# A change to a kernel

A Trainium2 kernel in Tile. Each change is traced through the code before it is run; then its result is given, and at the end why.

## The inputs

From the reference program:

~~~python
kernel_name = 'mk_adaln_d2_jaxref_r8_933be4'
~~~

The reference program's inputs, by name, type and shape:

~~~text
L0_attn_x: float32 [4, 1024, 128]
L0_attn_Wq: float32 [128, 128]
L0_attn_bq: float32 [128]
L0_attn_Wk: float32 [128, 128]
L0_attn_bk: float32 [128]
L0_attn_Wv: float32 [128, 128]
L0_attn_bv: float32 [128]
L0_attn_Wo: float32 [128, 128]
L0_attn_bo: float32 [128]
L0_ffn_gate_w: float32 [16, 128]
L0_ffn_gate_bias: float32 [16]
L0_ffn_w1: float32 [16, 64, 128]
L0_ffn_w2: float32 [16, 128, 64]
L0_ffn_w3: float32 [16, 64, 128]
L0_ffn_ws1: float32 [64, 128]
L0_ffn_ws2: float32 [128, 64]
L0_ffn_ws3: float32 [64, 128]
L0_c: float32 [4, 128]
L0_wmod: float32 [128, 768]
L1_attn_w_qkv: float32 [384, 128]
L1_attn_w_out: float32 [128, 128]
L1_ffn_wqkv: float32 [2, 128, 1536]
L1_ffn_q_scale: float32 [2, 64]
L1_ffn_k_scale: float32 [2, 64]
L1_ffn_wo: float32 [2, 512, 128]
L1_ffn_ln_g: float32 [2, 128]
L1_ffn_ln_b: float32 [2, 128]
L1_ffn_w1: float32 [2, 128, 682]
L1_ffn_b1: float32 [2, 682]
L1_ffn_w2: float32 [2, 341, 128]
L1_ffn_b2: float32 [2, 128]
L1_c: float32 [4, 128]
L1_wmod: float32 [128, 768]
~~~

## The kernel

This version passes the check below. Parts that the changes do not touch are left out, as marked.

~~~python
from contextlib import ExitStack
import numpy as np
import concourse.bass as bass
import concourse.tile as tile
from concourse import mybir
from concourse._compat import with_exitstack
from concourse.masks import make_identity
F32 = mybir.dt.float32
BF16 = mybir.dt.bfloat16
AF = mybir.ActivationFunctionType
ALU = mybir.AluOpType
AX = mybir.AxisListType
PSUM = bass.MemoryType.PSUM
P = 128
B, N, D = 4, 1024, 128
NT = N // P
BLK = 512
NB = N // BLK
NEG = -1.0e30
H0 = 16
E, INTER, TOPK, NG, TOPG = 16, 64, 4, 4, 2
PREFIX = 16
HEADS, DH, DEPTH = 8, 64, 2
# ... lines 24 to 29 stand in the diff
    for u in units:
        live.append(u)
        live = [x for x in live if next(x, u) is None]
    while live:
        live = [x for x in live if next(x, live) is None]
@with_exitstack
def adaln_blocks(ctx: ExitStack, tc: tile.TileContext, a: dict, out: bass.AP):
    nc = tc.nc
    pe, act, dve, pool = nc.tensor, nc.scalar, nc.vector, nc.gpsimd
    cp = ctx.enter_context(tc.tile_pool(name="const", bufs=1))
    res = ctx.enter_context(tc.tile_pool(name="res", bufs=1))
    def const(name, shape, dtype=F32):
        return cp.tile(shape, dtype, tag=name, name=name)
    def const0(name, shape):
        return c0.tile(shape, F32, tag=name, name=name)
    def bc(ap, shape):
        return ap.unsqueeze(len(ap.shape)).to_broadcast(shape)
    hp = ctx.enter_context(tc.tile_pool(name="hT", bufs=1))
    ctx0 = ctx.enter_context(ExitStack())
    c0 = ctx0.enter_context(tc.tile_pool(name="const0", bufs=1))
    xp = ctx0.enter_context(tc.tile_pool(name="xin", bufs=2))
    xin = []
    def load_x(b):
        t = xp.tile([P, NT, D], F32, tag="xin", name=f"xin{b}")
        nc.sync.dma_start(out=t, in_=a["x"][b * N : (b + 1) * N, :].rearrange("(t p) d -> p t d", p=P))
        xin.append(t)
    load_x(0)
    cT = const("cT", [P, 2, B])
    nc.scalar.dma_start(out=cT, in_=a["cT"])
    wmod = const0("wmod", [P, 2, 6 * D])
    nc.scalar.dma_start(out=wmod, in_=a["wmod"])
    wqv = const0("wqv", [P, 2, D])
    nc.scalar.dma_start(out=wqv, in_=a["wqv"])
    rows = const("rows", [P, R_END])
    nc.scalar.dma_start(out=rows, in_=a["rows"].partition_broadcast(P))
    cols = const("cols", [P, V_END])
# ... lines 66 to 82 stand in the diff
    pool.memset(ones, 1.0)
    eps = const("eps", [P, 1])
    pool.memset(eps, 1e-5)
    xT = [res.tile([P, N], F32, tag=f"xT{b}", name=f"xT{b}") for b in range(B)]
    mods = []
    with tc.tile_pool(name="modps", bufs=2, space=PSUM) as mp:
        sc = const("sc", [P, 2, B])
        act.activation(sc, cT, AF.Silu)
        for blk in range(2):
            ps = mp.tile([P, 6, B], F32, tag="mod", name=f"modps{blk}")
            for j in range(6):
                pe.matmul(ps[:, j, :], lhsT=wmod[:, blk, j * D : (j + 1) * D], rhs=sc[:, blk, :], start=True, stop=True)
            m = const(f"mod{blk}", [P, 6, B])
            dve.tensor_copy(m, ps)
            for j in (1, 4):
                dve.tensor_scalar(m[:, j, :], m[:, j, :], 1.0, None, ALU.add)
            for j in (2, 5):
                sgn = cp.tile([P, B], F32, tag=f"sgn{blk}{j}", name=f"sgn{blk}{j}")
                dve.tensor_scalar(sgn, m[:, j, :], 0.0, 2.0, ALU.is_ge, ALU.mult)
                mag = cp.tile([P, B], F32, tag=f"mag{blk}{j}", name=f"mag{blk}{j}")
                dve.tensor_scalar(mag, m[:, j, :], -1.0, None, ALU.mult)
                dve.tensor_tensor(mag, mag, m[:, j, :], ALU.max)
                dve.tensor_scalar(mag, mag, 0.25, None, ALU.max)
                dve.scalar_tensor_tensor(m[:, j, :], sgn, -1.0, mag, ALU.add, ALU.mult)
            mods.append(m)
    def layernorm(pp, wp, src, dst, scale, bias, name):
# ... lines 109 to 111 left out
        dve.tensor_tensor(xc, src, mean, ALU.subtract)
# ... lines 113 to 119 left out
        act.activation(sd, var[:, 0:4], AF.Sqrt, bias=eps)
# ... lines 121 to 128 left out
        act.activation(dst, xc, AF.Identity, bias=bias, scale=scale)
    def ln_all(src, jscale, jbias, m, pp, wp, name, before=None):
        hs = [hp.tile([P, N], F32, tag=f"hT{b}", name=f"{name}{b}") for b in range(B)]
# ... lines 132 to 141 left out
        return hs
    m = mods[0]
    with tc.tile_pool(name="p0", bufs=4, space=PSUM) as pp, tc.tile_pool(name="w0", bufs=3) as wp:
        def to_features(b, k):
            if k == 0 and b + 2 < B:
                load_x(b + 2)
            tp = pp.tile([P, BLK], F32, tag="tr", name=f"xtr_{b}_{k}")
            for i in range(4):
                pe.transpose(tp[:, i * P : (i + 1) * P], xin[b][:, 4 * k + i, :], ident)
            dve.tensor_copy(xT[b][:, k * BLK : (k + 1) * BLK], tp)
        hT = ln_all(xT, 1, 0, m, pp, wp, "h0", to_features)
# ... lines 153 to 160 left out
    w2 = const0("w2", [P, E // 2, D])
# ... lines 162 to 164 left out
    ws2 = const0("ws2", [INTER, D])
    nc.sync.dma_start(out=ws2, in_=a["ws2"])
    wqkv1 = const("wqkv1", [P, 3, D])
    nc.scalar.dma_start(out=wqkv1, in_=a["wqkv1"])
    wout1 = const("wout1", [P, D])
    nc.scalar.dma_start(out=wout1, in_=a["wout1"])
    tab = const("tab", [P, 2, NT, 2, DH])
    nc.sync.dma_start(out=tab, in_=a["tab"])
    wl = []
    for l in range(DEPTH):
        w = [const(f"wqkv_{l}", [P, 3, HEADS * DH]), const(f"wo_{l}", [P, 4, D]), const(f"w1_{l}", [P, 2 * HID]), const(f"w2_{l}", [P, 3, D])]
        nc.sync.dma_start(out=w[0], in_=a["wqkv"][l].rearrange("p (i c) -> p i c", i=3))
        nc.sync.dma_start(out=w[1], in_=a["wo"][l].rearrange("(c p) d -> p c d", p=P))
        nc.sync.dma_start(out=w[2], in_=a["mw1"][l])
# ... lines 179 to 191 stand in the diff
        tc.tile_pool(name="p1b", bufs=2, space=PSUM) as pmid,
        tc.tile_pool(name="p1c", bufs=2, space=PSUM) as pctx,
        tc.tile_pool(name="w1a", bufs=3) as wp,
    ):
        gabo = const("gabo", [P, B])
        dve.tensor_scalar(gabo, m[:, 2, :], cols[:, V_BO : V_BO + 1], None, ALU.mult)
        def linear(b, k, qT, cps):
            nm = f"{b}_{k}"
            ps = pqv.tile([P, 4, 2, D], F32, tag="qv", name=f"qv_{nm}")
            for i in range(4):
                t = 4 * k + i
                pe.matmul(ps[:, i, :, :], lhsT=hT[b][:, t * P : (t + 1) * P], rhs=wqv, start=True, stop=True)
            q = wp.tile([P, 4, D], F32, tag="q", name=f"q_{nm}")
            dve.tensor_tensor(q, ps[:, :, 0, :], rows[:, R_BQ : R_BQ + D].unsqueeze(1).to_broadcast([P, 4, D]), ALU.add)
            v = wp.tile([P, 4, D + 1], F32, tag="v", name=f"v_{nm}")
            pool.memset(v[:, :, D : D + 1], 1.0)
            dve.tensor_tensor(v[:, :, 0:D], ps[:, :, 1, :], rows[:, R_BV : R_BV + D].unsqueeze(1).to_broadcast([P, 4, D]), ALU.add)
            qg = q.rearrange("p i (h e) -> p (i h) e", e=8)
            red = wp.tile([P, 4 * H0], F32, tag="red", name=f"red_{nm}")
            dve.tensor_reduce(red, qg, AX.X, ALU.max)
            pool.tensor_tensor(qg, qg, bc(red, [P, 4 * H0, 8]), ALU.subtract)
            act.activation(q, q, AF.Exp)
            yield
            sm = wp.tile([P, 4 * H0], F32, tag="sm", name=f"sm_{nm}")
            dve.tensor_reduce(sm, qg, AX.X, ALU.add)
            dve.reciprocal(sm, sm)
            dve.scalar_tensor_tensor(qg, qg, s_attn, bc(sm, [P, 4 * H0, 8]), ALU.mult, ALU.mult)
            ek = wp.tile([P, 4, D], F32, tag="ek", name=f"ek_{nm}")
            act.activation(ek, q, AF.Exp)
            yield
            tp = pmid.tile([P, BLK], F32, tag="mid", name=f"qtr_{nm}")
            for i in range(4):
                pe.transpose(tp[:, i * P : (i + 1) * P], q[:, i, :], ident)
            act.copy(qT[:, k * BLK : (k + 1) * BLK], tp)
# ... lines 226 to 229 left out
            rs = wp.tile([P, 1], F32, tag="rs", name=f"rs_{b}")
# ... lines 231 to 235 left out
            tp = pmid.tile([P, BLK], F32, tag="mid", name=f"cxtr_{b}")
# ... lines 237 to 240 left out
            mps = pmid.tile([P, BLK], F32, tag="mid", name=f"mps_{b}")
# ... lines 242 to 247 left out
                ops = pmid.tile([P, BLK], F32, tag="mid", name=f"o0_{b}_{n}")
# ... lines 249 to 259 left out
    with tc.tile_pool(name="p2", bufs=4, space=PSUM) as pp, tc.tile_pool(name="w2a", bufs=3) as wp:
        hT = ln_all(xT, 4, 3, m, pp, wp, "h1")
    with (
        tc.tile_pool(name="p3", bufs=1, space=PSUM) as pgate,
        tc.tile_pool(name="p4", bufs=2, space=PSUM) as pp,
        tc.tile_pool(name="p4y", bufs=1, space=PSUM) as py,
        tc.tile_pool(name="w3", bufs=2) as wr,
        tc.tile_pool(name="w4", bufs=3) as wp,
    ):
# ... lines 269 to 284 left out
        def route(b):
# ... lines 286 to 294 left out
            kg = rank(gm, NG, triG, f"g{b}")
# ... lines 296 to 298 left out
            sg = sb.rearrange("p t (g e) -> p (t g) e", g=NG)
# ... lines 300 to 306 left out
        def experts(b, k, c, y):
            s = slice(k * BLK, (k + 1) * BLK)
            nm = f"{b}_{k}_{c}"
# ... lines 310 to 312 left out
            wb = ws13[:, 1, :] if shared else w3[:, c * P : (c + 1) * P]
            h1 = pp.tile([P, BLK], F32, tag="h1", name=f"h1_{nm}")
            pe.matmul(h1[:r], lhsT=wa, rhs=hT[b][:, s], start=True, stop=True)
            h3 = pp.tile([P, BLK], F32, tag="h3", name=f"h3_{nm}")
            pe.matmul(h3[:r], lhsT=wb, rhs=hT[b][:, s], start=True, stop=True)
            u = wp.tile([P, BLK], F32, tag="u", name=f"u_{nm}")
            act.activation(u[:r], h1[:r], AF.Silu)
            g = wp.tile([P, BLK], F32, tag="g", name=f"g_{nm}")
            dve.tensor_tensor(g[:r], u[:r], h3[:r], ALU.mult)
            if not shared:
                ce = wp.tile([P, 4, 2, INTER], F32, tag="ce", name=f"ce_{nm}")
                w = combs[b][:, 4 * k : 4 * k + 4, 2 * c : 2 * c + 2]
                pool.tensor_copy(ce, bc(w, [P, 4, 2, INTER]))
                cw = pp.tile([P, BLK], F32, tag="cw", name=f"cw_{nm}")
                for i in range(4):
                    pe.transpose(cw[:, i * P : (i + 1) * P], ce[:, i, :, :].rearrange("p j e -> p (j e)"), ident)
                dve.tensor_tensor(g, g, cw, ALU.mult)
            yield
            pe.matmul(y, lhsT=ws2 if shared else w2[:, c, :], rhs=g[:r], start=(c == 0), stop=shared)
            if shared:
                dve.scalar_tensor_tensor(xT[b][:, s], y, m[:, 5, b : b + 1], xT[b][:, s], ALU.mult, ALU.add)
        def expert_units():
            route(0)
            for b in range(B):
                for k in range(NB):
                    if k == NB - 1 and b + 1 < B:
                        route(b + 1)
                    y = py.tile([P, BLK], F32, tag="y", name=f"y_{b}_{k}")
                    for c in range(E // 2 + 1):
                        yield experts(b, k, c, y)
        staggered(expert_units())
    ctx0.close()
    m = mods[1]
# ... lines 346 to 472 stand in the diff
        h = wp.tile([P, N], F32, tag="hs", name=f"hs_{nm}")
        pool.memset(h[64:128, 0:1], 0.0)
        dve.tensor_copy(h[0:64, :], yT[b][0:64, :])
        dve.tensor_copy(h[64:128, 1:N], yT[b][64:128, 0 : N - 1])
        return h
    for l in range(DEPTH):
        wqkv, wo, w1l, w2l = wl[l]
        with (
            tc.tile_pool(name=f"p8s{l}", bufs=3, space=PSUM) as pscore,
            tc.tile_pool(name=f"p8m{l}", bufs=5, space=PSUM) as pmid,
            tc.tile_pool(name=f"w8t{l}", bufs=1) as wt,
            tc.tile_pool(name=f"w8r{l}", bufs=6) as ring,
            tc.tile_pool(name=f"w8{l}", bufs=2) as wp,
        ):
            ab = wt.tile([P, 2, NT, 2, DH], F32, tag="ab", name=f"ab_{l}")
            qk0 = R_QK + l * 2 * DH
            f = "p t w e -> p t (w e)"
            pool.tensor_tensor(
                ab[:, 0].rearrange(f), tab[:, 0].rearrange(f), rows[:, qk0 : qk0 + 2 * DH].unsqueeze(1).to_broadcast([P, NT, 2 * DH]), ALU.mult
            )
            for w in range(2):
                for half in range(2):
                    to, of = slice(32 * half, 32 * half + 32), qk0 + w * DH + 32 - 32 * half
                    pool.tensor_tensor(
                        ab[:, 1, :, w, to], tab[:, 1, :, w, to], rows[:, of : of + 32].unsqueeze(1).to_broadcast([P, NT, 32]), ALU.mult
                    )
            kept = {}
            def project(b, t, w, hs):
                nt = f"{l}_{b}_{t}_{w}"
                ps = pmid.tile([P, BLK], F32, tag="mid", name=f"qk_{nt}")
                pe.matmul(ps, lhsT=hs[:, t * P : (t + 1) * P], rhs=wqkv[:, w, :], start=True, stop=True)
# ... lines 504 to 507 left out
                dve.tensor_reduce(rn, sq, AX.X, ALU.add)
                dve.tensor_scalar(rn, rn, 1.0e-24, None, ALU.max)
                act.activation(rn, rn, AF.Sqrt)
                dve.reciprocal(rn, rn)
                qn = wp.tile([P, HEADS, DH], F32, tag="qn", name=f"qn_{nt}", bufs=4)
                dve.tensor_tensor(qn, ph, bc(rn, [P, HEADS, DH]), ALU.mult)
                rb = wp.tile([P, HEADS, DH], F32, tag="rb", name=f"rb_{nt}", bufs=3)
                for half in range(2):
                    to, of = slice(32 * half, 32 * half + 32), slice(32 - 32 * half, 64 - 32 * half)
                    sin = ab[:, 1, t, w, to].unsqueeze(1).to_broadcast([P, HEADS, 32])
                    pool.tensor_tensor(rb[:, :, to], qn[:, :, of], sin, ALU.mult)
                dve.tensor_tensor(qn, qn, ab[:, 0, t, w, :].unsqueeze(1).to_broadcast([P, HEADS, DH]), ALU.mult)
                qf, rf = qn.rearrange("p h e -> p (h e)"), rb.rearrange("p h e -> p (h e)")
                pool.tensor_tensor(qf, qf, rf, ALU.add)
                yield
                yield
                tp = pmid.tile([P, BLK], F32, tag="mid", name=f"qktr_{nt}")
                for i in range(4):
                    pe.transpose(tp[:, i * P : (i + 1) * P], qf[:, i * P : (i + 1) * P], ident)
                o = ring.tile([P, 4, P], F32, tag=f"qk{w}", name=f"qkT_{nt}")
                act.copy(o.rearrange("p i q -> p (i q)"), tp)
                kept[b, t, w] = o
            def values(b, t, hs):
                nt = f"{l}_{b}_{t}"
                ps = pmid.tile([P, BLK], F32, tag="mid", name=f"v_{nt}")
                pe.matmul(ps, lhsT=hs[:, t * P : (t + 1) * P], rhs=wqkv[:, 2, :], start=True, stop=True)
                v = ring.tile([P, HEADS, DH + 1], F32, tag="v", name=f"vs_{nt}")
                pool.memset(v[:, :, DH : DH + 1], 1.0)
                act.copy(v[:, :, 0:DH], ps.rearrange("p (h e) -> p h e", e=DH))
                ve = ring.tile([P, HEADS, DH + 1], F32, tag="ve", name=f"ve_{nt}")
                pool.tensor_copy(ve[0:64], v[0:64])
                if t == 0:
                    pool.memset(ve[64:128], 0.0)
                else:
                    pool.tensor_copy(ve[64:128], kept[b, t - 1, "v"][64:128])
                kept[b, t, "v"], kept[b, t, "ve"] = v, ve
                yield
            def attend(b, t, j):
                nt = f"{l}_{b}_{t}_{j}"
# ... lines 547 to 553 stand in the diff
                    pe.matmul(S[0:64, h, 0:64], lhsT=q[rw, h, 0:64], rhs=k[rw, h, 0:64], start=False, stop=last and t == 0)
                    if t > 0:
                        kb = kept[b, t - 1, 1]
                        pe.matmul(S[0:64, h, 64:128], lhsT=q[rw, h, 0:64], rhs=kb[rw, h, 64:128], start=False, stop=last)
                    pe.matmul(S[64:128, h, :], lhsT=q[rw, h, 64:128], rhs=k[rw, h, :], start=False, stop=last)
                nmx = wp.tile([P, 4], F32, tag="nmx", name=f"nmx_{nt}", bufs=4)
                dve.tensor_reduce(nmx, S, AX.X, ALU.max)
                dve.tensor_scalar(nmx, nmx, -8.0, None, ALU.mult)
                pr = wp.tile([P, 4, P], F32, tag="pr", name=f"pr_{nt}", bufs=3)
                for h in range(4):
                    act.activation(pr[:, h, :], S[:, h, :], AF.Exp, bias=nmx[:, h : h + 1], scale=8.0)
                yield
                yield
                tp = pmid.tile([P, BLK], F32, tag="mid", name=f"ptr_{nt}")
                for h in range(4):
                    pe.transpose(tp[:, h * P : (h + 1) * P], pr[:, h, :], ident)
                pt = wp.tile([P, 4, P], F32, tag="pt", name=f"pt_{nt}", bufs=3)
                dve.tensor_copy(pt.rearrange("p h q -> p (h q)"), tp)
                yield
                yield
                o = pmid.tile([P, BLK], F32, tag="mid", name=f"o_{nt}")
                o = o[:, 0 : 4 * (DH + 1)].rearrange("p (h e) -> p h e", e=DH + 1)
                for h in range(4):
                    for half, vv in ((0, kept[b, t, "ve"]), (1, kept[b, t, "v"])):
                        qs = slice(64 * half, 64 * half + 64)
                        pe.matmul(o[qs, h, :], lhsT=pt[:, h, qs], rhs=vv[:, 2 * h + j, :], start=True, stop=True)
                rs = wp.tile([P, 4, 1], F32, tag="rs", name=f"rs_{nt}", bufs=4)
                dve.reciprocal(rs, o[:, :, DH : DH + 1])
                if j == 0:
                    kept[b, t, "o"] = wp.tile([P, 4, 2, DH], F32, tag="on", name=f"on_{nt}", bufs=3)
                on = kept[b, t, "o"]
                dve.tensor_tensor(on[:, :, j, :], o[:, :, 0:DH], rs.to_broadcast([P, 4, DH]), ALU.mult)
# ... lines 586 to 588 left out
                tp = pmid.tile([P, BLK], F32, tag="mid", name=f"otr_{nt}")
                for i in range(4):
                    pe.transpose(tp[:, i * P : (i + 1) * P], on[:, i, :, :].rearrange("p j e -> p (j e)"), ident)
                i = t % 4
                if i == 0:
                    kept[b, "os"] = wp.tile([P, 4, BLK], F32, tag="os", name=f"os_{nt}")
                os = kept[b, "os"]
# ... lines 596 to 600 left out
                yp = pmid.tile([P, BLK], F32, tag="mid", name=f"yp_{nt}")
# ... lines 602 to 604 left out
            def local_units():
                ahead = 3
                hs = None
                for n in range(B * NT + ahead):
                    b, t = divmod(n, NT)
                    if b < B:
                        if t == 0:
                            hs = shifted(wp, b, f"a{l}_{b}")
# ... lines 613 to 620 left out
        with (
            tc.tile_pool(name=f"p9l{l}", bufs=2, space=PSUM) as pp,
            tc.tile_pool(name=f"p9{l}", bufs=2, space=PSUM) as pag,
            tc.tile_pool(name=f"w9h{l}", bufs=1) as whn,
            tc.tile_pool(name=f"w9{l}", bufs=3) as wp,
        ):
            hn = [whn.tile([P, N], F32, tag=f"hn{b}", name=f"hn{l}_{b}") for b in range(B)]
            def norm_units():
                for b in range(B):
                    hs = shifted(wp, b, f"m{l}_{b}")
# ... lines 631 to 634 left out
            def mlp(b, k, j, r, y):
                s = slice(k * BLK, (k + 1) * BLK)
                nm = f"{l}_{b}_{k}_{j}"
                ap = pag.tile([P, BLK], F32, tag="a", name=f"a_{nm}")
                pe.matmul(ap[:r], lhsT=w1l[:, j * P : j * P + r], rhs=hn[b][:, s], start=True, stop=True)
                gp = pag.tile([P, BLK], F32, tag="g", name=f"gm_{nm}")
                pe.matmul(gp[:r], lhsT=w1l[:, HID + j * P : HID + j * P + r], rhs=hn[b][:, s], start=True, stop=True)
                ba, bg = V_B1 + 6 * l + j, V_B1 + 6 * l + 3 + j
                g = wp.tile([P, BLK], F32, tag="ge", name=f"ge_{nm}")
                act.activation(g[:r], gp[:r], AF.Gelu, bias=cols[:r, bg : bg + 1])
                u = wp.tile([P, BLK], F32, tag="um", name=f"um_{nm}")
                dve.scalar_tensor_tensor(u[:r], ap[:r], cols[:r, ba : ba + 1], g[:r], ALU.add, ALU.mult)
                yield
                pe.matmul(y, lhsT=w2l[:r, j, :], rhs=u[:r], start=(j == 0), stop=(j == 2))
                if j == 2:
                    dve.scalar_tensor_tensor(yT[b][:, s], y, cols[:, V_B2 + l : V_B2 + l + 1], yT[b][:, s], ALU.add, ALU.add)
            def mlp_units():
                for b in range(B):
                    for k in range(NB):
                        y = pag.tile([P, BLK], F32, tag="y", name=f"ym{l}_{b}_{k}")
# ... lines 655 to 658 left out
    with tc.tile_pool(name="p10", bufs=4, space=PSUM) as pp, tc.tile_pool(name="w10", bufs=3) as wp:
        for b in range(B):
            for k in range(NB):
                s = slice(k * BLK, (k + 1) * BLK)
                dve.scalar_tensor_tensor(xT[b][:, s], yT[b][:, s], m[:, 5, b : b + 1], xT[b][:, s], ALU.mult, ALU.add)
                tp = pp.tile([P, BLK], F32, tag="tr", name=f"otr_{b}_{k}")
                for i in range(4):
                    pe.transpose(tp[:, i * P : (i + 1) * P], xT[b][:, k * BLK + i * P : k * BLK + (i + 1) * P], ident)
                o = wp.tile([P, 4, D], F32, tag="o", name=f"out_{b}_{k}")
                act.copy(o.rearrange("p t d -> p (t d)"), tp)
                r0 = b * N + k * BLK
                nc.sync.dma_start(out=out[r0 : r0 + BLK, :].rearrange("(t p) d -> p t d", p=P), in_=o)
def _masks():
    p = np.arange(P)[:, None]
    s = np.arange(P)[None, :]
# ... lines 674 to 691 stand in the diff
    return np.concatenate(parts)[None, :].astype(np.float32)
def _rotary():
    f = np.float32
    half = np.arange(0, DH, 2, dtype=f)
    inv = (f(1.0) / f(10000.0) ** (half / f(DH))).astype(f)
    t = np.arange(N, dtype=f)
    fr = t[:, None] * inv[None, :]
    fr = np.concatenate([fr, fr], -1)
    base = ((half + f(0.4 * DH)) / f(1.4 * DH)).astype(f)
    power = ((t - f(N // 2)) / f(32.0)).astype(f)
    scale = base[None, :] ** power[:, None]
    scale = np.concatenate([scale, scale], -1)
    sign = np.concatenate([-np.ones(DH // 2, f), np.ones(DH // 2, f)])
    cos, sin = np.cos(fr), np.sin(fr) * sign
    tab = np.stack([np.stack([cos * scale, cos / scale], 1), np.stack([sin * scale, sin / scale], 1)])
    return np.ascontiguousarray(tab.reshape(2, NT, P, 2, DH).transpose(2, 0, 1, 3, 4)).astype(f)
def _layout(i):
    c = np.ascontiguousarray
    z = np.zeros
    b1 = z((DEPTH, 2, 3 * P), np.float32)
    b1[:, :, :HID] = i["L1_ffn_b1"].reshape(DEPTH, 2, HID)
    cols = np.concatenate(
        [
            i["L0_attn_bo"].reshape(1, D),
# ... lines 716 to 720 left out
    ).T
    rows = np.concatenate(
        [
# ... lines 724 to 726 left out
            np.stack([i["L1_ffn_q_scale"], i["L1_ffn_k_scale"]], 1).reshape(-1),
        ]
    )[None, :]
    return {
        "x": c(i["L0_attn_x"].reshape(B * N, D)),
        "cT": c(np.stack([i["L0_c"].T, i["L1_c"].T], 1)),
        "wmod": c(np.stack([i["L0_wmod"], i["L1_wmod"]], 1)),
        "wqv": c(np.stack([i["L0_attn_Wq"], i["L0_attn_Wv"]], 1)),
        "wo0": c(i["L0_attn_Wo"]),
        "rows": c(rows),
        "cols": c(cols),
        "wgate": c(i["L0_ffn_gate_w"].T),
        "w1": c(i["L0_ffn_w1"].reshape(E * INTER, D).T),
        "w3": c(i["L0_ffn_w3"].reshape(E * INTER, D).T),
        "w2": c(i["L0_ffn_w2"].transpose(0, 2, 1).reshape(E * INTER, D)),
        "ws13": c(np.stack([i["L0_ffn_ws1"].T, i["L0_ffn_ws3"].T], 1)),
        "ws2": c(i["L0_ffn_ws2"].T),
        "wqkv1": c(i["L1_attn_w_qkv"].T.reshape(D, 3, D)),
        "wout1": c(i["L1_attn_w_out"].T),
        "wqkv": c(i["L1_ffn_wqkv"]),
        "wo": c(i["L1_ffn_wo"]),
# ... lines 748 to 753 stand in the diff
    }
def kernel(**inputs):
    import concourse.bacc as bacc
    from concourse.bass_utils import run_bass_kernel_spmd
    arrays = _layout({k: np.asarray(v) for k, v in inputs.items()})
    nc = bacc.Bacc("TRN2", target_bir_lowering=False, num_devices=1)
    aps = {
        k: nc.dram_tensor(f"in_{k}", list(v.shape), mybir.dt.from_np(v.dtype), kind="ExternalInput").ap() for k, v in arrays.items()
    }
    out = nc.dram_tensor("out_0", [B * N, D], F32, kind="ExternalOutput").ap()
    with tile.TileContext(nc) as tc:
        adaln_blocks(tc, aps, out)
    r = run_bass_kernel_spmd(nc, [{f"in_{k}": v for k, v in arrays.items()}], core_ids=[0])
    return r.results[0]["out_0"].reshape(B, N, D)
~~~

## The check

Each version is built for the chip and then run in the instruction-level simulator with its race detector on. The run must end, and the outputs must be finite and agree with the reference within bounds. A version can fail by a data race, a semaphore race, a deadlock, NaN or inf, wrong values, a read of memory that it has not written, or a refusal by the build. The simulator fills memory that was never written with NaN and refuses most reads of bytes that still belong to an earlier tile. Tile gives a tile its slot at its first write; tiles of one tag take their slots in the order in which the code first writes them, while other ready work may be reordered; a deadlock over slots is found when the kernel is built.

## Change 1, to the kernel above

~~~diff
--- before.py
+++ after.py
@@ -24,6 +24,7 @@
 HID = 341
 CH = (128, 128, 85)
 V_BO, V_LG, V_LB, V_B1, V_B2, V_END = 0, 1, 3, 5, 17, 19
+C1_END = 1360
 R_BQ, R_BV, R_GB, R_QK, R_END = 0, 128, 256, 272, 272 + 2 * 2 * DH
 def staggered(units):
     live = []
@@ -66,17 +67,14 @@
     nc.scalar.dma_start(out=cols, in_=a["cols"])
     wo0 = const0("wo0", [P, D])
     nc.scalar.dma_start(out=wo0, in_=a["wo0"])
-    hm = const("hm", [P, H0 + 4 + 2 * H0])
+    hm = const("hm", [P, H0 + 4])
     nc.scalar.dma_start(out=hm, in_=a["headmask"])
     hm16, hm4 = hm[:, 0:H0], hm[:, H0 : H0 + 4]
-    vgm = hm[:, H0 + 4 :].rearrange("p (g h) -> p g h", g=2)
     load_x(1)
     ident = const("ident", [P, P])
     make_identity(nc, ident)
     identb = const("identb", [P, P], BF16)
     dve.tensor_copy(identb, ident)
-    rep = const("rep", [PREFIX, P])
-    dve.tensor_copy(rep.rearrange("p (h g) -> p h g", h=8), ident[0:PREFIX, 0:PREFIX].unsqueeze(1).to_broadcast([PREFIX, 8, PREFIX]))
     avg = const("avg", [P, P])
     pool.memset(avg, 1.0 / D)
     ones = const("ones", [P, P])
@@ -179,13 +177,22 @@
         for j, r in enumerate(CH):
             nc.sync.dma_start(out=w[3][:r, j, :], in_=a["mw2"][l][j * P : j * P + r, :])
         wl.append(w)
-    mk = const("masks", [P, 4, P], BF16)
-    mkg = const("maskg", [P, PREFIX], BF16)
+    mk = const("masks", [P, 2, P], BF16)
+    hx = const("hx", [P, 96])
+    nc.sync.dma_start(out=hx, in_=a["hx"])
+    cb1 = const("cb1", [P, C1_END], BF16)
     with tc.tile_pool(name="mkp", bufs=1) as wp:
-        mk32 = wp.tile([P, 4 * P + PREFIX], F32, tag="mk32", name="mk32")
+        mk32 = wp.tile([P, 2 * P], F32, tag="mk32", name="mk32")
         nc.sync.dma_start(out=mk32, in_=a["masks"])
-        dve.tensor_copy(mk.rearrange("p i k -> p (i k)"), mk32[:, 0 : 4 * P])
-        dve.tensor_copy(mkg, mk32[:, 4 * P :])
+        dve.tensor_copy(mk.rearrange("p i k -> p (i k)"), mk32)
+        c32 = wp.tile([P, C1_END], F32, tag="c32", name="c32")
+        nc.sync.dma_start(out=c32, in_=a["cb1"])
+        dve.tensor_copy(cb1, c32)
+    mks = cb1[:, 0:224].rearrange("p (v k) -> p v k", v=2)
+    rk, eh, mt = cb1[:, 224:352], cb1[:, 352:480], cb1[:, 480:576]
+    mt0 = cb1[:, 576:960].rearrange("p (c k) -> p c k", c=4)
+    eg = cb1[:, 960:1216].rearrange("p (g k) -> p g k", g=2)
+    rg, mg = cb1[:, 1216:1344], cb1[:, 1344:1360]
     s_attn = float((8.0**0.5) ** -0.25)
     with (
         tc.tile_pool(name="p1a", bufs=2, space=PSUM) as pqv,
@@ -346,127 +353,176 @@
     with tc.tile_pool(name="p5", bufs=4, space=PSUM) as pp, tc.tile_pool(name="w5", bufs=3) as wp:
         hT = ln_all(xT, 1, 0, m, pp, wp, "h2")
     scale1 = float(1.0 / np.sqrt(np.float32(8.0)))
+    KB = 32
+    W3 = 3 * KB
+    NC = N // KB
     with (
-        tc.tile_pool(name="p6s", bufs=3, space=PSUM) as pscore,
-        tc.tile_pool(name="p6o", bufs=1, space=PSUM) as pone,
-        tc.tile_pool(name="p6m", bufs=3, space=PSUM) as pmid,
+        tc.tile_pool(name="p6s", bufs=4, space=PSUM) as pS,
+        tc.tile_pool(name="p6t", bufs=2, space=PSUM) as pT,
+        tc.tile_pool(name="p6o", bufs=1, space=PSUM) as pO,
+        tc.tile_pool(name="p6m", bufs=1, space=PSUM) as pM,
         tc.tile_pool(name="w6b", bufs=2) as wb,
-        tc.tile_pool(name="w6k", bufs=4) as wk,
-        tc.tile_pool(name="w6", bufs=2) as wp,
+        tc.tile_pool(name="w6", bufs=3) as wp,
     ):
-        for b in range(B):
-            k_prev = v_prev = None
+        hm32, hm64 = hx[:, 0:32], hx[:, 32:96]
+        def attend1(b):
+            q1 = wb.tile([P, N], F32, tag="q", name=f"q1_{b}")
+            kt = wb.tile([P, N], F32, tag="k", name=f"k1_{b}", bufs=1)
+            kx = wb.tile([P, NC, 4, KB], F32, tag="kx", name=f"kx_{b}")
+            kg = wb.tile([P, H0, PREFIX], F32, tag="kg", name=f"kg_{b}")
+            nmt = wb.tile([P, N + 2 * KB], BF16, tag="nmt", name=f"nmt_{b}")
+            pool.memset(nmt[:, N:], 0.0)
             for k in range(NB):
                 s = slice(k * BLK, (k + 1) * BLK)
-                nm = f"{b}_{k}"
-                qp = pmid.tile([P, BLK], F32, tag="mid", name=f"q1_{nm}")
+                qp = pM.tile([P, BLK], F32, tag="mid", name=f"qp_{b}_{k}")
                 pe.matmul(qp, lhsT=wqkv1[:, 0, :], rhs=hT[b][:, s], start=True, stop=True)
-                q = wb.tile([P, 5, BLK], F32, tag="q", name=f"q1s_{nm}")
-                act.copy(q[:, 4, :], qp)
+                act.activation(q1[:, s], qp, AF.Copy, scale=scale1)
+                kp = pM.tile([P, BLK], F32, tag="mid", name=f"kp_{b}_{k}")
+                pe.matmul(kp, lhsT=wqkv1[:, 1, :], rhs=hT[b][:, s], start=True, stop=True)
+                dve.tensor_copy(kt[:, s], kp)
                 for i in range(4):
-                    if i % 2:
-                        act.activation(q[:, i, :], qp, AF.Copy, scale=hm4[:, i : i + 1])
-                    else:
-                        dve.tensor_scalar(q[:, i, :], qp, hm4[:, i : i + 1], None, ALU.mult)
-                kp = pmid.tile([P, BLK], F32, tag="mid", name=f"k1_{nm}")
-                pe.matmul(kp, lhsT=wqkv1[:, 1, :], rhs=hT[b][:, s], start=True, stop=True)
-                kt = wb.tile([P, BLK], F32, tag="k", name=f"k1s_{nm}", bufs=3)
-                dve.tensor_copy(kt, kp)
+                    c0 = 16 * k + 4 * i
+                    pool.tensor_tensor(
+                        kx[:, c0 : c0 + 4],
+                        kt[:, c0 * KB : (c0 + 4) * KB].rearrange("p (c k) -> p c k", k=KB).unsqueeze(2).to_broadcast([P, 4, 4, KB]),
+                        hm4.unsqueeze(1).unsqueeze(3).to_broadcast([P, 4, 4, KB]),
+                        ALU.mult,
+                    )
                 if k == 0:
-                    kgl = wb.tile([P, H0, PREFIX], F32, tag="kg", name=f"kg_{b}")
                     pool.tensor_tensor(
-                        kgl, kt[:, 0:PREFIX].unsqueeze(1).to_broadcast([P, H0, PREFIX]), bc(hm16, [P, H0, PREFIX]), ALU.mult
+                        kg, kt[:, 0:PREFIX].unsqueeze(1).to_broadcast([P, H0, PREFIX]), bc(hm16, [P, H0, PREFIX]), ALU.mult
                     )
-                oT = pone.tile([P, BLK], F32, tag="oT", name=f"oT_{nm}")
-                for i in range(4):
-                    t = 4 * k + i
-                    nt = f"{b}_{t}"
-                    ts = slice(i * P, (i + 1) * P)
-                    vp = pmid.tile([P, BLK], F32, tag="mid", name=f"v1_{nt}")
-                    pe.matmul(vp[:, 0:D], lhsT=hT[b][:, t * P : (t + 1) * P], rhs=wqkv1[:, 2, :], start=True, stop=True)
-                    v = wk.tile([P, H0, 9], F32, tag="v", name=f"v1s_{nt}")
-                    pool.memset(v[:, :, 8:9], 1.0)
-                    act.copy(v[:, :, 0:8], vp[:, 0:D].rearrange("p (h e) -> p h e", e=8))
-                    ve = wk.tile([P, H0, 9], F32, tag="ve", name=f"ve1_{nt}")
-                    pool.tensor_copy(ve[0:64], v[0:64])
-                    if t == 0:
-                        pool.memset(ve[64:128], 0.0)
-                    else:
-                        pool.tensor_copy(ve[64:128], v_prev[64:128])
-                    if t == 0:
-                        gp = pmid.tile([P, BLK], F32, tag="mid", name=f"vg_{b}")
-                        pe.matmul(gp[:, 0 : H0 * 9], lhsT=rep, rhs=v[0:PREFIX].rearrange("p h e -> p (h e)"), start=True, stop=True)
-                        vg = wb.tile([P, 2, H0, 9], F32, tag="vg", name=f"vgs_{b}")
-                        for g in range(2):
-                            dve.tensor_tensor(
-                                vg[:, g], gp[:, 0 : H0 * 9].rearrange("p (h e) -> p h e", e=9), bc(vgm[:, g, :], [P, H0, 9]), ALU.mult
-                            )
-                    sg = pone.tile([P, H0, PREFIX], F32, tag="sg", name=f"sg_{nt}")
-                    sgf = sg.rearrange("p h g -> p (h g)")
-                    if t == 0:
-                        pe.matmul(sg, lhsT=identb, rhs=mkg.unsqueeze(1).to_broadcast([P, H0, PREFIX]), start=True, stop=False)
-                    pe.matmul(sgf, lhsT=q[:, 4, ts], rhs=kgl.rearrange("p h g -> p (h g)"), start=(t > 0), stop=True)
-                    mx = wp.tile([P, H0], F32, tag="mx", name=f"mx_{nt}")
-                    mg = wp.tile([P, H0], F32, tag="mg", name=f"mg_{nt}")
-                    dve.tensor_reduce(mg, sg, AX.X, ALU.max)
-                    sl = []
+            vp = pM.tile([P, D], F32, tag="mid", name=f"vgp_{b}")
+            hr = wb.tile([P, 8, PREFIX], F32, tag="hrg", name=f"hrg_{b}")
+            pool.tensor_copy(hr, hT[b][:, 0:PREFIX].unsqueeze(1).to_broadcast([P, 8, PREFIX]))
+            pe.matmul(vp, lhsT=hr.rearrange("p h k -> p (h k)"), rhs=wqkv1[:, 2, :], start=True, stop=True)
+            vg = wb.tile([P, 2, 64], F32, tag="vg", name=f"vg_{b}")
+            dve.tensor_tensor(vg, vp.rearrange("p (g c) -> p g c", g=2), hm64.unsqueeze(1).to_broadcast([P, 2, 64]), ALU.mult)
+            vbs, pts, pgs = {}, {}, {}
+            HB = 256
+            def values(t):
+                hr = wp.tile([P, 4, 4, KB], F32, tag="hr", name=f"hr_{b}_{t}")
+                pool.tensor_copy(hr, hT[b][:, t * P : (t + 1) * P].rearrange("p (c k) -> p c k", k=KB).unsqueeze(2).to_broadcast([P, 4, 4, KB]))
+                vp = pM.tile([P, 4, D], F32, tag="mid", name=f"vp_{b}_{t}")
+                for c in range(4):
+                    pe.matmul(vp[:, c, :], lhsT=hr[:, c].rearrange("p h k -> p (h k)"), rhs=wqkv1[:, 2, :], start=True, stop=True)
+                v = wp.tile([P, 16, 32], F32, tag="vb", name=f"vb_{b}_{t}", bufs=5)
+                dve.tensor_tensor(v, vp.rearrange("p c (j e) -> p (c j) e", e=32), hm32.unsqueeze(1).to_broadcast([P, 16, 32]), ALU.mult)
+                vbs[t] = v
+            def maxima(t):
+                nt = f"{b}_{t}"
+                S = [pS.tile([P, 4, W3 + PREFIX], F32, tag="s", name=f"s_{nt}_{j}") for j in range(4)]
+                for j in range(4):
+                    pe.matmul(S[j], lhsT=identb, rhs=mks[:, min(t, 1), :].unsqueeze(1).to_broadcast([P, 4, W3 + PREFIX]), start=True, stop=False)
+                for a in range(4):
+                    i = 4 * t + a
+                    lo = max(0, 2 - i)
                     for j in range(4):
                         rw = slice(32 * j, 32 * j + 32)
-                        S = pscore.tile([P, 4, P], F32, tag="s", name=f"s_{nt}_{j}")
-                        msk = mk[:, 0 if t == 0 else 1, :].unsqueeze(1).to_broadcast([P, 4, P])
-                        pe.matmul(S, lhsT=identb, rhs=msk, start=True, stop=False)
-                        for h in range(4):
-                            qe, qo = q[rw, h, i * P : i * P + 64], q[rw, h, i * P + 64 : (i + 1) * P]
-                            last = h == 3
-                            pe.matmul(S[0:64, h, 0:64], lhsT=qe, rhs=kt[rw, i * P : i * P + 64], start=False, stop=last and t == 0)
-                            if t > 0:
-                                kb, at = (kt, i * P - 64) if i else (k_prev, BLK - 64)
-                                pe.matmul(S[0:64, h, 64:128], lhsT=qe, rhs=kb[rw, at : at + 64], start=False, stop=last)
-                            pe.matmul(S[64:128, h, :], lhsT=qo, rhs=kt[rw, ts], start=False, stop=last)
-                        dve.tensor_reduce(mx[:, 4 * j : 4 * j + 4], S, AX.X, ALU.max)
-                        hs = slice(4 * j, 4 * j + 4)
-                        dve.tensor_tensor(mx[:, hs], mx[:, hs], mg[:, hs], ALU.max)
-                        nmx = wp.tile([P, 4], F32, tag="nmx", name=f"nmx_{nt}_{j}", bufs=4)
-                        dve.tensor_scalar(nmx, mx[:, hs], -scale1, None, ALU.mult)
-                        pr = wp.tile([P, 4, P], F32, tag="pr", name=f"pr_{nt}_{j}", bufs=4)
-                        for h in range(4):
-                            act.activation(pr[:, h, :], S[:, h, :], AF.Exp, bias=nmx[:, h : h + 1], scale=scale1)
-                        tp = pmid.tile([P, BLK], F32, tag="mid", name=f"ptr_{nt}_{j}")
-                        for h in range(4):
-                            pe.transpose(tp[:, h * P : (h + 1) * P], pr[:, h, :], ident)
-                        pt = wp.tile([P, 4, P], F32, tag="pt", name=f"pt_{nt}_{j}", bufs=5)
-                        dve.tensor_copy(pt.rearrange("p h q -> p (h q)"), tp)
-                        sl.append(pt)
-                    pg = wp.tile([P, H0, PREFIX], F32, tag="pg", name=f"pg_{nt}")
-                    dve.tensor_tensor(pg, sg, bc(mx, [P, H0, PREFIX]), ALU.subtract)
-                    act.activation(pg, pg, AF.Exp, scale=scale1)
-                    tp = pmid.tile([P, BLK], F32, tag="mid", name=f"pgtr_{nt}")
+                        o = S[j][32 * a : 32 * a + 32, :, lo * KB : W3].rearrange("p h (c k) -> p h c k", k=KB)
+                        pe.matmul(
+                            o,
+                            lhsT=q1[rw, i * KB : (i + 1) * KB],
+                            rhs=kx[rw, i - 2 + lo : i + 1].rearrange("p c h k -> p h c k"),
+                            start=False,
+                            stop=False,
+                        )
+                for j in range(4):
+                    rw = slice(32 * j, 32 * j + 32)
+                    pe.matmul(S[j][:, :, W3:], lhsT=q1[rw, t * P : (t + 1) * P], rhs=kg[rw, 4 * j : 4 * j + 4, :], start=False, stop=True)
+                mx = wp.tile([P, H0], F32, tag="mx", name=f"mx_{nt}")
+                for j in range(4):
+                    dve.tensor_reduce(mx[:, 4 * j : 4 * j + 4], S[j], AX.X, ALU.max, negate=True)
+                nm = wp.tile([P, 4, 2, H0], BF16, tag="nm", name=f"nm_{nt}")
+                mxb = mx.unsqueeze(1).to_broadcast([P, 4, H0])
+                dve.tensor_copy(nm[:, :, 0, :], mxb)
+                dve.tensor_tensor(nm[:, :, 1, :], mxb, nm[:, :, 0, :], ALU.subtract)
+                tp = pM.tile([P, P], BF16, tag="mid", name=f"nmtr_{nt}")
+                pe.transpose(tp, nm.rearrange("p r l h -> p (r l h)"), identb)
+                act.copy(nmt[:, t * P : (t + 1) * P], tp)
+            def weights(t):
+                nt = f"{b}_{t}"
+                for jp in (0, 2):
+                    T = {}
+                    for j in (jp, jp + 1):
+                        rw = slice(32 * j, 32 * j + 32)
+                        T[j] = pT.tile([P, 4, W3], F32, tag="t", name=f"t_{nt}_{j}")
+                        if t == 0:
+                            m0 = mt0[rw]
+                        else:
+                            m0 = mt[rw].unsqueeze(1).to_broadcast([32, 4, W3])
+                        pe.matmul(T[j], lhsT=rk[rw], rhs=m0, start=True, stop=False)
+                    for j in (jp, jp + 1):
+                        rw = slice(32 * j, 32 * j + 32)
+                        win = nmt[rw, t * P : t * P + W3]
+                        win = bass.AP(tensor=win.tensor, offset=win.offset, ap=[win.ap[0], [KB, 4], [1, W3]])
+                        pe.matmul(T[j], lhsT=eh[rw], rhs=win, start=False, stop=False)
+                    for c in range(4):
+                        q0 = (4 * t + c) * KB
+                        w = min(W3, N - q0)
+                        for j in (jp, jp + 1):
+                            rw = slice(32 * j, 32 * j + 32)
+                            pe.matmul(T[j][:, c, 0:w], lhsT=kx[rw, 4 * t + c].rearrange("p h k -> p (h k)"), rhs=q1[rw, q0 : q0 + w], start=False, stop=(c == 3))
+                    for j in (jp, jp + 1):
+                        pt = wp.tile([P, 4, W3], F32, tag="pt", name=f"pt_{nt}_{j}", bufs=20)
+                        act.activation(pt, T[j], AF.Exp)
+                        pts[t, j] = pt
+            def prefix(m):
+                s = slice(m * HB, (m + 1) * HB)
+                G = pT.tile([P, 2, HB], F32, tag="t", name=f"g_{b}_{m}")
+                for g in range(2):
+                    pe.matmul(G[:, g, :], lhsT=kg[:, 8 * g : 8 * g + 8, :].rearrange("p h k -> p (h k)"), rhs=q1[:, s], start=True, stop=False)
+                    pe.matmul(G[:, g, :], lhsT=eg[0:32, g, :], rhs=nmt[0:32, s], start=False, stop=(m > 0))
+                    if m == 0:
+                        pe.matmul(G[:, g, 0:PREFIX], lhsT=rg[0:PREFIX], rhs=mg[0:PREFIX], start=False, stop=True)
+                pg = wp.tile([P, 2, HB], F32, tag="pg", name=f"pg_{b}_{m}", bufs=2)
+                act.activation(pg, G, AF.Exp)
+                pgs[m] = pg
+            def outputs(m, os):
+                O = pO.tile([P, 2, HB], F32, tag="o", name=f"o_{b}_{m}")
+                at = (m % 2) * HB
+                for x in range(2):
                     for g in range(2):
-                        pe.transpose(tp[:, g * P : (g + 1) * P], pg[:, 8 * g : 8 * g + 8, :].rearrange("p h g -> p (h g)"), ident)
-                    pgT = wp.tile([P, 2, P], F32, tag="pgT", name=f"pgT_{nt}")
-                    act.copy(pgT.rearrange("p g q -> p (g q)"), tp[:, 0 : 2 * P])
-                    o = pmid.tile([P, BLK], F32, tag="mid", name=f"o1_{nt}")
-                    o = o[:, 0 : H0 * 9]
-                    for g in range(2):
-                        pe.matmul(o, lhsT=pgT[:, g, :], rhs=vg[:, g].rearrange("p h e -> p (h e)"), start=(g == 0), stop=False)
-                    for h in range(H0):
-                        hc = slice(9 * h, 9 * h + 9)
-                        for half, vv in ((0, ve), (1, v)):
-                            qs = slice(64 * half, 64 * half + 64)
-                            pe.matmul(o[qs, hc], lhsT=sl[h // 4][:, h % 4, qs], rhs=vv[:, h, :], start=False, stop=(h == H0 - 1))
-                    ov = o.rearrange("p (h e) -> p h e", e=9)
-                    rs = wp.tile([P, H0, 1], F32, tag="rs", name=f"rs1_{nt}")
-                    dve.reciprocal(rs, ov[:, :, 8:9])
-                    on = wp.tile([P, H0, 8], F32, tag="on", name=f"on_{nt}")
-                    dve.tensor_tensor(on, ov[:, :, 0:8], rs.to_broadcast([P, H0, 8]), ALU.mult)
-                    pe.transpose(oT[:, ts], on.rearrange("p h e -> p (h e)"), ident)
-                    v_prev = v
-                k_prev = kt
-                os = wb.tile([P, BLK], F32, tag="os", name=f"os_{nm}")
-                act.copy(os, oT)
-                yp = pmid.tile([P, BLK], F32, tag="mid", name=f"y1_{nm}")
+                        pe.matmul(O[64 * g : 64 * g + 64, x, :], lhsT=hm64 if x else vg[:, g, :], rhs=pgs[m][:, g, :], start=(x == 0), stop=False, skip_group_check=True)
+                cs = [c for c in range(8 * m - 2, 8 * m + 8) if c >= 0]
+                for c in cs:
+                    lo, hi = max(c * KB, m * HB), min(c * KB + W3, (m + 1) * HB)
+                    for x in range(2):
+                        for j in range(4):
+                            pe.matmul(
+                                O[32 * j : 32 * j + 32, x, lo - m * HB : hi - m * HB],
+                                lhsT=hm32 if x else vbs[c // 4][:, 4 * (c % 4) + j, :],
+                                rhs=pts[c // 4, j][:, c % 4, lo - c * KB : hi - c * KB],
+                                start=False,
+                                stop=(c == cs[-1]),
+                                skip_group_check=True,
+                            )
+                rs = wp.tile([P, HB], F32, tag="rs", name=f"rs_{b}_{m}", bufs=2)
+                dve.reciprocal(rs, O[:, 1, :])
+                dve.tensor_tensor(os[:, at : at + HB], O[:, 0, :], rs, ALU.mult)
+            maxima(0)
+            os = None
+            for t in range(NT):
+                if t + 1 < NT:
+                    maxima(t + 1)
+                values(t)
+                weights(t)
+                if t % 2 == 0:
+                    continue
+                m = t // 2
+                if m % 2 == 0:
+                    os = wb.tile([P, BLK], F32, tag="os", name=f"os_{b}_{t}")
+                prefix(m)
+                outputs(m, os)
+                if m % 2 == 0:
+                    continue
+                k = m // 2
+                s = slice(k * BLK, (k + 1) * BLK)
+                yp = pM.tile([P, BLK], F32, tag="mid", name=f"y1_{b}_{k}")
                 pe.matmul(yp, lhsT=wout1, rhs=os, start=True, stop=True)
-                dve.scalar_tensor_tensor(xT[b][:, s], yp, m[:, 2, b : b + 1], xT[b][:, s], ALU.mult, ALU.add)
+                dve.scalar_tensor_tensor(xT[b][:, s], yp, mods[1][:, 2, b : b + 1], xT[b][:, s], ALU.mult, ALU.add)
+        for b in range(B):
+            attend1(b)
     with tc.tile_pool(name="p7", bufs=4, space=PSUM) as pp, tc.tile_pool(name="w7", bufs=3) as wp:
         yT = ln_all(xT, 4, 3, m, pp, wp, "h3")
     def shifted(wp, b, nm):
@@ -547,7 +603,7 @@
                 rw = slice(64 * j, 64 * j + 64)
                 q, k = kept[b, t, 0], kept[b, t, 1]
                 S = pscore.tile([P, 4, P], F32, tag="s", name=f"s_{nt}")
-                msk = mk[:, 2 if t == 0 else 3, :].unsqueeze(1).to_broadcast([P, 4, P])
+                msk = mk[:, 0 if t == 0 else 1, :].unsqueeze(1).to_broadcast([P, 4, P])
                 pe.matmul(S, lhsT=identb, rhs=msk, start=True, stop=False)
                 for h in range(4):
                     last = h == 3
@@ -674,18 +730,44 @@
     even = np.where(s < 64, s, s - 128)
     key = np.where(p < 64, even, s)
     out = []
-    for lo, width in ((PREFIX, 63), (0, 64)):
-        for first in (True, False):
-            ok = (p >= key) & (p - key <= width)
-            if first:
-                ok &= key >= lo
-            out.append(np.where(ok, 0.0, NEG))
-    out.append(np.where(np.arange(PREFIX)[None, :] <= p, 0.0, NEG))
+    for first in (True, False):
+        ok = (p >= key) & (p - key <= 64)
+        if first:
+            ok &= key >= 0
+        out.append(np.where(ok, 0.0, NEG))
     return np.concatenate(out, 1).astype(np.float32)
+def _window_consts():
+    p = np.arange(P)[:, None]
+    c = np.arange(P)[None, :]
+    out = []
+    for first in (True, False):
+        s = np.arange(96)[None, :]
+        d = p % 32 + 64 - s
+        ok = (d >= 0) & (d < 64)
+        if first:
+            ok &= p - d >= PREFIX
+        out.append(np.where(ok, 0.0, NEG))
+        g = np.arange(PREFIX)[None, :]
+        out.append(np.where((g <= p) | (not first), 0.0, NEG))
+    out.append(p % 32 == c % 32)
+    out.append(p % 16 == 4 * (p // 32) + c // 32)
+    w = np.arange(96)[None, :]
+    d = w - p % 32
+    ok = (d >= 0) & (d < 64)
+    out.append(np.where(ok, 0.0, NEG))
+    for i in range(4):
+        out.append(np.where(ok & (32 * i + p % 32 >= PREFIX), 0.0, NEG))
+    for g in range(2):
+        out.append((p < 32) & (p % 16 == 8 * g + c // 16))
+    out.append(p == c % 16)
+    out.append(np.where(np.arange(PREFIX)[None, :] >= p, 0.0, NEG))
+    return np.concatenate([x.astype(np.float32) for x in out], 1)
+def _own_head():
+    p = np.arange(P)[:, None]
+    return np.concatenate([p // n == np.arange(w)[None, :] // 8 for n, w in ((32, 32), (16, 64))], 1).astype(np.float32)
 def _head_masks():
     p = np.arange(P)[:, None]
-    h = np.arange(H0)[None, :]
-    parts = [p // 8 == h, (p // 8) % 4 == np.arange(4)[None, :], h == p // 16, h == 8 + p // 16]
+    parts = [p // 8 == np.arange(H0)[None, :], (p // 8) % 4 == np.arange(4)[None, :]]
     return np.concatenate(parts, 1).astype(np.float32)
 def _tri():
     parts = [(np.arange(n)[None, :] < np.arange(n)[:, None]).reshape(-1) for n in (E, NG)]
@@ -748,6 +830,8 @@
         "mw1": c(i["L1_ffn_w1"]),
         "mw2": c(i["L1_ffn_w2"]),
         "masks": _masks(),
+        "cb1": _window_consts(),
+        "hx": _own_head(),
         "headmask": _head_masks(),
         "tri": _tri(),
         "tab": _rotary(),
~~~

### Trace

1. The hunks in order.
   - Hunk 1 adds `C1_END = 1360`.
   - Hunk 2 narrows `hm` to 20 columns and removes `vgm` and `rep`.
   - Hunk 3 cuts `mk` to two masks, removes `mkg`, and adds `hx` [P,96] and `cb1` [P,1360] BF16 with eight views.
   - Hunk 4 rewrites layer-1 attention. PSUM pools are pS 4, pT 2, pO 1, pM 1. SBUF pools are w6b and w6.
   - Hunk 5 moves mask indices 2/3 to 0/1.
   - Hunk 6 changes `_masks`, adds `_window_consts` and `_own_head`, and trims `_head_masks`.
   - Hunk 7 adds `cb1` and `hx` to the input dict.

2. Do the host widths match the views? `_window_consts` gives 96+16+96+16 = 224, then 128 (352), 128 (480), 96 (576), 4·96 (960), 2·128 (1216), 128 (1344), 16 (1360). Every view boundary agrees. `_own_head` gives 32+64 = 96, `_head_masks` 16+4 = 20, and `_masks` 2·128 = `mk32`. The kept masks are the old (0, 64) pair, now at 0 and 1, as `attend` indexes them. The printed uses of `rep`, `vgm` and `mkg` all leave with the old block.

3. Names. `attend1` assigns `m`, `c0` and `k` locally, while the outer `m` is `mods[1]` and the outer `c0` is a pool. The residual line reads `mods[1][:, 2, b : b + 1]`, so the shadowing does no harm, and `const0` keeps its own closure. In `maxima`, `a` is only a loop variable; the input dict is not read there.

4. PSUM space. S is 4·112·4 = 1792 B, T is 1536 B, G and O are 2048 B each, and "mid" is at most 2048 B. Each fits one bank, and 4+2+1+1 = 8 banks. The earlier pools have closed.

5. SBUF space. w6b holds kx 16384·2, q 4096·2, k 4096, kg 2048, nmt 2176·2, hrg and vg 1024 each, and os 4096, about 56 KiB. w6 holds hr 6 KiB, vb 10 KiB, pt 1536·20 = 30 KiB, pg 4 KiB, rs 2 KiB and small tiles, about 53 KiB. The printed constants come to about 43 KiB, xT 16 KiB and hT 16 KiB. The sum is near 185 KiB against about 208 KiB. Constants in omitted lines are not counted. Other phases grow by about 2 KiB.

6. `maxima(0)`. The mask matmul starts all of S[j] with 4·112 = 448 columns. For a=0, `lo`=2 and kx[0:1] goes to columns 64:96. For a=1, `lo`=1 and kx[0:2] goes to 32:96. For a=2 and 3 three chunks are written. The columns skipped stand for negative keys, and the mask has `p - d >= PREFIX` false there, so they hold NEG. At t=7, a=3, i=31, kx[29:32] ends at NC=32. The operand [32,4,3,32] has three free dims. Row tile j writes only S[j], so no two narrow row tiles share a bank.

7. Is the band right? Query minus key is p%32+64−s, kept for 0 to 63, which equals the old width 63. The first tile also requires key ≥ 16. At t=1 the smallest key is 65, so no exclusion is needed. The prefix columns use g ≤ p at t=0. `q1` carries `scale1`, so scores and maxima are on one scale.

8. The negated maxima. `negate=True` gives −max. `nm` holds high and low BF16 halves in order (r l h), so after the transpose partition 32r+16l+h holds one half. `eh[rw]` selects p%16 == 4j + c//32, which sums both halves of the right head. Is a BF16 PSUM tile legal? The Trainium skill's PSUM page says a transpose writes its input dtype uncast. The 128 contiguous elements form aligned pairs, so each lands at its own address. ScalarE may read BF16 there.

9. The handmade window. `win` reads t·128 to t·128 + 3·32 + 96 = t·128+192. At t=0 that reaches 192, into the columns of tile 1, and `maxima(t + 1)` is called before `weights(t)`. At t=7 it ends at 1088 = N+2·KB, and `pool.memset(nmt[:, N:], 0.0)` fills 1024:1088. No unwritten byte is read, and the partition step stays `win.ap[0]`.

10. `weights`. T is fully covered by the `rk` matmul: mask row p%32, column w, kept for 0 ≤ w−k < 64. The t=0 masks exclude keys below 16 per chunk. At t=7 widths are 96, 96, 64, 32. The uncovered tails hold mask plus zero, so exp gives 0 or 1, finite and unused. The stop flag falls only on c=3, a sub-range of the started region. The retained `attend` has the same form, with stop only on its last head, and no later start hits the bank before the read. Banks T[j] and T[j+1] each receive one row tile.

11. `prefix`. G rows are (h key). `kg` masked by `hm16` keeps each head's dims, `eg` adds the maxima for heads 8g.., and `rg`/`mg` mask future keys at m=0. For g=1, `start=True` clears the bank's bits after g=0 has finished; its data stays.

12. `outputs`: can the bits go wrong? x=0,g=0 starts and clears quadrants 0 and 1. x=0,g=1 clears 2 and 3. The x=1 matmuls then find clear bits in columns 256:512 and overwrite. No later start touches O. Could an x=1 matmul, whose `hm64` is ready early, be moved ahead of the starts? Accesses to one bank within a tensor are tracked, and two TensorE instructions keep queue order, so the starts stay first.

13. Chunk ranges. At m=0, c runs 0..7, with c=7 covering columns 224:256. At m=1, c=6 gives 256:288, c=7 gives 256:320 and c=15 gives 480:512, reading pts of t=1, 2, 3. At m=3, c=22..31 ends at 1024. vb row (h k) times `hm32` keeps head p//32, and output partition 32j+e is head 4j+e//8, the order that `wout1` expects. The denominator uses the same `hm32`/`hm64` and includes key 0, or the maximal key, so it is above zero.

14. Slots. When `outputs(m)` comes, t=2m−1..2m+1 are live: 12 pt of 20 and 3 vb of 5. S needs four slots and has four; each frees after its reduce, which reads the results of earlier PE work. The single "mid" and "o" slots free through ACT or DVE reads of earlier matmuls. `os` is read by yp after both halves are written. No cycle appears.

15. Engine rules. GpSimd operands `kt`, `hT`, `hm4`, `nmt` are all SBUF. Each DVE operation has at most one PSUM tensor input. Matmul pairs are F32/F32 or BF16/BF16. Output starts at 0/32/64/96 are legal tile positions.

16. Weighing. No fault was found. The riskiest access is the x=1 half of O written without its own start; the x-outer loop with `start=(x == 0)`, kept in queue order, closes it. Next comes the window past N, closed by the memset. What remains is acceptance of partial stops and the handmade pattern. The forecast is a pass.

Verdict before the run: it passes the check (chance of passing: 81 in 100).

### Result

The version passed the check. It also gave the right result on a Trainium2 chip.

## Why change 1 passed

A near version deadlocked:

~~~text
DeadlockException: Deadlock detected!
Tile nmt_2_4727 (needed by I-4728, InstMemset from kernel.py::374) is waiting for a slot of tag 'nmt' of pool 'w6b' (bufs=2); all of that tag's slots are held by nmt_0_2585, nmt_1_3656.
Tile hrg_3_5822 (needed by I-5823, InstTensorCopy from kernel.py::397) is waiting for a slot of tag 'hrg' of pool 'w6b' (bufs=2); all of that tag's slots are held by hrg_1_3680, hrg_2_4751.
Tile s_1_1_0_3724 (needed by I-3728, InstMatmult from kernel.py::415) is waiting for a slot of tag 's' of pool 'p6s' (bufs=4); all of that tag's slots are held by s_1_0_0_3685, s_1_0_1_3686, s_1_0_2_3687, s_1_0_3_3688.
[cut]
~~~

From that version to this one (the hunks that bear on the fault; one other is left out):

~~~diff
--- before.py
+++ after.py
@@ -406,5 +407,5 @@
                 for c in range(4):
                     pe.matmul(vp[:, c, :], lhsT=hr[:, c].rearrange("p h k -> p (h k)"), rhs=wqkv1[:, 2, :], start=True, stop=True)
-                v = wp.tile([P, 16, 32], F32, tag="vb", name=f"vb_{b}_{t}", bufs=4)
+                v = wp.tile([P, 16, 32], F32, tag="vb", name=f"vb_{b}_{t}", bufs=5)
                 dve.tensor_tensor(v, vp.rearrange("p c (j e) -> p (c j) e", e=32), hm32.unsqueeze(1).to_broadcast([P, 16, 32]), ALU.mult)
                 vbs[t] = v
@@ -464,25 +465,24 @@
                             pe.matmul(T[j][:, c, 0:w], lhsT=kx[rw, 4 * t + c].rearrange("p h k -> p (h k)"), rhs=q1[rw, q0 : q0 + w], start=False, stop=(c == 3))
                     for j in (jp, jp + 1):
-                        pt = wp.tile([P, 4, W3], F32, tag="pt", name=f"pt_{nt}_{j}", bufs=16)
+                        pt = wp.tile([P, 4, W3], F32, tag="pt", name=f"pt_{nt}_{j}", bufs=20)
                         act.activation(pt, T[j], AF.Exp)
                         pts[t, j] = pt
-            def prefix(k):
-                s = slice(k * BLK, (k + 1) * BLK)
+            def prefix(m):
+                s = slice(m * HB, (m + 1) * HB)
+                G = pT.tile([P, 2, HB], F32, tag="t", name=f"g_{b}_{m}")
                 for g in range(2):
-                    G = pT.tile([P, BLK], F32, tag="t", name=f"g_{b}_{k}_{g}")
-                    pe.matmul(G, lhsT=kg[:, 8 * g : 8 * g + 8, :].rearrange("p h k -> p (h k)"), rhs=q1[:, s], start=True, stop=False)
-                    pe.matmul(G, lhsT=eg[0:32, g, :], rhs=nmt[0:32, s], start=False, stop=(k > 0))
-                    if k == 0:
-                        pe.matmul(G[:, 0:PREFIX], lhsT=rg[0:PREFIX], rhs=mg[0:PREFIX], start=False, stop=True)
-                    pg = wp.tile([P, BLK], F32, tag="pg", name=f"pg_{b}_{k}_{g}", bufs=4)
-                    act.activation(pg, G, AF.Exp)
-                    pgs[k, g] = pg
+                    pe.matmul(G[:, g, :], lhsT=kg[:, 8 * g : 8 * g + 8, :].rearrange("p h k -> p (h k)"), rhs=q1[:, s], start=True, stop=False)
+                    pe.matmul(G[:, g, :], lhsT=eg[0:32, g, :], rhs=nmt[0:32, s], start=False, stop=(m > 0))
+                    if m == 0:
+                        pe.matmul(G[:, g, 0:PREFIX], lhsT=rg[0:PREFIX], rhs=mg[0:PREFIX], start=False, stop=True)
+                pg = wp.tile([P, 2, HB], F32, tag="pg", name=f"pg_{b}_{m}", bufs=2)
+                act.activation(pg, G, AF.Exp)
+                pgs[m] = pg
             def outputs(m, os):
-                HB = 256
                 O = pO.tile([P, 2, HB], F32, tag="o", name=f"o_{b}_{m}")
                 at = (m % 2) * HB
                 for x in range(2):
                     for g in range(2):
-                        pe.matmul(O[64 * g : 64 * g + 64, x, :], lhsT=hm64 if x else vg[:, g, :], rhs=pgs[m // 2, g][:, at : at + HB], start=(x == 0), stop=False, skip_group_check=True)
+                        pe.matmul(O[64 * g : 64 * g + 64, x, :], lhsT=hm64 if x else vg[:, g, :], rhs=pgs[m][:, g, :], start=(x == 0), stop=False, skip_group_check=True)
                 cs = [c for c in range(8 * m - 2, 8 * m + 8) if c >= 0]
                 for c in cs:
@@ -508,14 +508,18 @@
                 values(t)
                 weights(t)
-                if t % 4 == 3:
-                    prefix(t // 4)
+                if t % 2 == 0:
+                    continue
+                m = t // 2
+                if m % 2 == 0:
                     os = wb.tile([P, BLK], F32, tag="os", name=f"os_{b}_{t}")
-                    k = t // 4
-                    outputs(2 * k, os)
-                    outputs(2 * k + 1, os)
-                    s = slice(k * BLK, (k + 1) * BLK)
-                    yp = pM.tile([P, BLK], F32, tag="mid", name=f"y1_{b}_{k}")
-                    pe.matmul(yp, lhsT=wout1, rhs=os, start=True, stop=True)
-                    dve.scalar_tensor_tensor(xT[b][:, s], yp, m[:, 2, b : b + 1], xT[b][:, s], ALU.mult, ALU.add)
+                prefix(m)
+                outputs(m, os)
+                if m % 2 == 0:
+                    continue
+                k = m // 2
+                s = slice(k * BLK, (k + 1) * BLK)
+                yp = pM.tile([P, BLK], F32, tag="mid", name=f"y1_{b}_{k}")
+                pe.matmul(yp, lhsT=wout1, rhs=os, start=True, stop=True)
+                dve.scalar_tensor_tensor(xT[b][:, s], yp, mods[1][:, 2, b : b + 1], xT[b][:, s], ALU.mult, ALU.add)
         for b in range(B):
             attend1(b)
~~~

The easiest place to break is how long `pt` and `vb` stay in use. `outputs(m)` reads chunks `range(8 * m - 2, 8 * m + 8)`, so it reaches back one tile. Here it runs after each odd `t` and needs tiles 2m−1 to 2m+1: 12 `pt` of `bufs=20` and 3 `vb` of `bufs=5`.

The near version ran `prefix` and `outputs` only under `if t % 4 == 3`. Its second group started at chunk 14, in tile 3, after `weights(7)`. Tiles 3 to 7 need 20 `pt` and 5 `vb`, against `bufs=16` and `bufs=4`. The new tile-7 buffers wait for tile 3's readers. Those readers follow `prefix`, whose `G` shares tag `t` with tile 7's scores, and these cannot drain without `pt` slots.

The printed message names neither tag. `nmt_0_2585` still held shows batch 0 unfinished, and the `hrg` and `s` waits of later batches are likely consequences of that. The rule, from the code and the stated slot behaviour: a tag must hold every tile still awaiting a reader that cannot run before the next allocation. By count, either the earlier drain or the larger `bufs` would suffice; neither was run alone.

The trace in hindsight. The forecast was right. Step 14 decided it: "12 pt of 20 and 3 vb of 5" recounts correctly from tiles 2m−1 to 2m+1, and step 13's chunk ranges support it.

Step 5 is false in "Other phases grow by about 2 KiB". The constants grow by 1920 B, but the `mkp` scope also goes from 2112 to 6464 B, so that phase grows by 6272 B.

The result settles step 16's doubts about partial stops and the handmade window, and the chip run gave the right values. The total in step 5 left out unprinted constants; the build shows that the space sufficed.

To carry over. When a consumer looks back one tile and runs only after a group of tiles, count group plus look-back against each tag's `bufs`, and check whether the consumer's own buffers queue behind the producers of that group.
